# A change to a kernel

A Trainium2 kernel in raw Bass. Each change is traced through the code before it is run; then its result is given, and at the end why.

## The inputs

The reference program's inputs, by name, type and shape:

~~~text
L0_attn_x: float32 [2, 2048, 256]
L0_attn_Wq: float32 [256, 256]
L0_attn_bq: float32 [256]
L0_attn_Wk: float32 [256, 256]
L0_attn_bk: float32 [256]
L0_attn_Wv: float32 [256, 256]
L0_attn_bv: float32 [256]
L0_attn_Wo: float32 [256, 256]
L0_attn_bo: float32 [256]
L0_ffn_gamma_x: float32 [256]
L0_ffn_gamma_slot: float32 [256]
L0_ffn_slot_embeds: float32 [8, 128, 256]
L0_ffn_w1: float32 [256, 1024]
L0_ffn_w2: float32 [1024, 256]
L0_c: float32 [2, 256]
L0_wmod: float32 [256, 1536]
L1_attn_ln_gamma: float32 [256]
L1_attn_ln_beta: float32 [256]
L1_attn_W_in: float32 [256, 1160]
L1_attn_b_in: float32 [1160]
L1_attn_A_log: float32 [8]
L1_attn_D_skip: float32 [8]
L1_attn_dt_bias: float32 [8]
L1_attn_W_out: float32 [512, 256]
L1_attn_b_out: float32 [256]
L1_ffn_gate_w: float32 [16, 256]
L1_ffn_Wg: float32 [16, 512, 256]
L1_ffn_Wu: float32 [16, 512, 256]
L1_ffn_Wd: float32 [16, 256, 512]
L1_ffn_Ws_g: float32 [512, 256]
L1_ffn_Ws_u: float32 [512, 256]
L1_ffn_Ws_d: float32 [256, 512]
L1_c: float32 [2, 256]
L1_wmod: float32 [256, 1536]
~~~

## The kernel

This version passes the check below. Parts that the changes do not touch are left out, as marked.

~~~python
import concourse.bass as bass
from concourse import mybir
from contextlib import ExitStack
F32 = mybir.dt.float32
BF16 = mybir.dt.bfloat16
I32 = mybir.dt.int32
ALU = mybir.AluOpType
FR = mybir.dt.float32r
ACT = mybir.ActivationFunctionType
AX = mybir.AxisListType.X
P = 128
B, T, C = 2, 2048, 256
CH = C // P
NTB = T // P
NT = B * NTB
GT = 4
GW = GT * P
# ... lines 18 to 28 left out
    def sb(name, shape, dt=F32):
        return ctx.enter_context(nc.sbuf_tensor(name, shape, dt))
# ... lines 31 to 40 left out
def over(row, n):
    return row.unsqueeze(1).to_broadcast([row.shape[0], n, row.shape[-1]])
def exact_matmul(nc, out, ah, al, bh, bl, start, stop):
    nc.tensor.matmul(out, ah, bh, start=start, stop=False)
    nc.tensor.matmul(out, al, bh, start=False, stop=False)
# ... lines 46 to 71 left out
def attention(nc, m, w):
    scale = float(C) ** -0.5
    with ExitStack() as ctx:
        sb, ps, sem = setup(nc, ctx)
# ... lines 76 to 131 left out
        GROUPS = [(b, g) for b in range(B) for g in reversed(range(NG))]
# ... lines 133 to 161 left out
        def width(n, g):
# ... lines 163 to 254 left out
        def _(pe):
# ... lines 256 to 259 left out
            def modulation(job):
                l, b, c = MODS[job[1]]
                dst = free(job)
# ... lines 263 to 270 left out
            def key_in_query(job):
                dst = free(job)
# ... lines 273 to 294 left out
            def turn(job):
                _, p, o = job
                dst = free(job)
# ... lines 298 to 303 left out
            def query(job):
                _, p, o = job
                dst, cols = free(job), slice(slot(p) * GW, (slot(p) + 1) * GW)
# ... lines 307 to 311 left out
            def value(job):
                _, p, o = job
                dst, b = free(job), GROUPS[p][0]
# ... lines 315 to 321 left out
            def scores(n):
# ... lines 323 to 332 left out
                for g in range(blocks[n]):
                    w = width(n, g)
                    dst = pS[:, bank[n] + g * GW:bank[n] + g * GW + w]
# ... lines 336 to 344 left out
            def transposes(job):
                _, n, g = job
                dst = free(job)
# ... lines 348 to 463 left out
        def _(dve):
# ... lines 465 to 482 left out
            def key_part(p):
                dst = along[:, tile(p):tile(p) + GT]
# ... lines 485 to 489 left out
            def low(job):
# ... lines 491 to 505 left out
                elif kind == "w":
                    nc.vector.tensor_tensor(m.wqkl[:].rearrange("p k c -> p (k c)"), src, m.wqkh[:].rearrange("p k c -> p (k c)").bitcast(F32),
                                            ALU.subtract).then_inc(s["lo_done"], 1)
                elif kind == "k":
                    cols = slice(slot(p) * GW, (slot(p) + 1) * GW)
                    nc.vector.tensor_tensor(kl[:, o, cols], src, kh[:, o, cols].bitcast(F32), ALU.subtract).then_inc(s["lo_done"], 1)
                elif kind == "q":
                    nc.vector.scalar_tensor_tensor(out=ql[:, p % 2, o, :], in0=src, scalar=m.qb[:, o:o + 1], in1=qh[:, p % 2, o, :].bitcast(F32),
                                                   op0=ALU.add, op1=ALU.subtract).then_inc(s["lo_done"], 1)
                elif kind == "v":
                    t = slot(p) * GT + o * 2
                    two = lambda v: v[:, t:t + 2, :].rearrange("p t c -> p (t c)")
                    nc.vector.tensor_tensor(two(vl), src, two(vh).bitcast(F32), ALU.subtract).then_inc(s["lo_done"], 1)
                else:
                    w, r = width(p, o), prob[job] % RING
                    nc.vector.tensor_tensor(pl[:, r, 0:w], src[:, 0:w], ph[:, r, 0:w].bitcast(F32), ALU.subtract).then_inc(s["lo_done"], 1)
            def maxima(n):
# ... lines 523 to 525 left out
                for g in range(blocks[n]):
                    dve.wait_ge(s["s_ready"], blocks_to[n] + g + 1)
                    nc.vector.reduce_max(part[:, n % 2, g:g + 1], pS[:, bank[n] + g * GW:bank[n] + g * GW + width(n, g)], axis=AX).then_inc(s["part_done"], 1)
# ... lines 529 to 534 left out
                nc.vector.tensor_scalar(nmax[:, two], lifted[:, two], along[:, t:t + 1], -scale, ALU.subtract, ALU.mult).then_inc(s["nmax_done"], 1)
# ... lines 536 to 547 left out
            def stats(p):
# ... lines 549 to 555 left out
                nc.vector.tensor_tensor(tmp, st[:, :, 1], st[:, :, 4], ALU.subtract).then_inc(s["stat_a"], 1)
# ... lines 557 to 563 left out
            def weights_low(b):
                dve.wait_ge(s["v_high"], b + 1)
                nc.vector.tensor_tensor(m.wvol[:, b], wvo, m.wvoh[:, b].bitcast(F32), ALU.subtract).then_inc(s["v_low"], 1)
            def output_weights():
                dve.wait_ge(s["raw_done"], 1)
                dve.wait_ge(s["lo_done"], at["m", 1, 0] + 1)
                nc.vector.tensor_tensor(wvo, raw_wvo, over(m.mod[:, 0, GA, :], CH), ALU.mult).then_inc(s["gated"], 1)
# ... lines 571 to 627 left out
STATE, HEADS = 64, 8
INNER = 2 * C
HD = INNER // HEADS
PROJ = 2 * INNER + 2 * STATE + HEADS
ZX = 2 * INNER
DT0 = ZX + 2 * STATE
def soft_mixture(nc, m, w):
    with ExitStack() as ctx:
        sb, ps, sem = setup(nc, ctx)
# ... lines 637 to 705 left out
        def _(sp):
            sp.dma_start(gx, w["gamma_x"].partition_broadcast(P)).then_inc(s["gx_in"], 16)
# ... lines 708 to 712 left out
            def state_mods(b):
                sp.dma_start(umod[b][:], m.mod_dram[1][b, SA:GA + 1, :].partition_broadcast(P)).then_inc(s["mods_in"], 16)
                sp.dma_start(ubout[b][:], w["b_out"].partition_broadcast(P)).then_inc(s["mods_in"], 16)
# ... lines 716 to 722 left out
            sp.dma_start(uwdt, w["W_in"][:, DT0:PROJ].rearrange("(h p) n -> p h n", p=P)).then_inc(s["small_in"], 16)
            sp.dma_start(ugb, w["ln_cols"]).then_inc(s["small_in"], 16)
            sp.dma_start(ubdt, w["b_in"][DT0:PROJ].partition_broadcast(P)).then_inc(s["small_in"], 16)
            sp.dma_start(ubdt2, w["dt_bias"].partition_broadcast(P)).then_inc(s["small_in"], 16)
# ... lines 727 to 737 left out
            sp.wait_ge(s["y_ready"], B * E)
# ... lines 739 to 745 left out
        def _(pool):
            def power(n):
                b, q = n // PAIRS, n % PAIRS
                tiles = slice(b * NTB + 2 * q, b * NTB + 2 * q + 2)
                pool.wait_ge(s["u_c"], n + 1)
                nc.gpsimd.tensor_tensor(m.rstd[:, tiles], m.rstd[:, tiles], m.neghalf[:, 0:2], ALU.pow).then_inc(s["u_pow"], 1)
            def state_rows(b):
                power(b * PAIRS)
                for q in range(PAIRS):
# ... lines 755 to 761 left out
                    nc.gpsimd.tensor_tensor(h, h, over(ubout[b][:], 2), ALU.add).then_inc(s["u_add"], 1)
                    pool.wait_ge(s["u_add"], n + 1)
                    nc.gpsimd.tensor_tensor(h, h, over(umod[b][:, GA], 2), ALU.mult).then_inc(s["u_gate"], 1)
# ... lines 765 to 779 left out
        def _(dve):
            def modulate(b, g):
# ... lines 782 to 784 left out
                elif b:
                    dve.wait_ge(s["y_ready"], b * E)
                    dve.wait_ge(s["stat4"], 1)
                for k in range(GT):
                    t = b * NTB + g * GT + k
                    nc.vector.scalar_tensor_tensor(out=hg[:, g % 2, k, :], in0=m.x[:, t, :], scalar=m.mean[:, t:t + 1], in1=m.mod[:, b, CB, :],
                                                   op0=ALU.subtract, op1=ALU.mult).then_inc(s["centred"], 1)
# ... lines 792 to 809 left out
            def turned_low(b, g):
# ... lines 811 to 813 left out
                if b:
                    dve.wait_ge(s["y_ready"], b * E)
                nc.vector.tensor_tensor(xTl[:, :, cols], staged(g), xTh[:, :, cols].bitcast(F32), ALU.subtract).then_inc(s["xT_low"], 1)
# ... lines 817 to 850 left out
            def shift(b, e):
                if e == 0:
                    dve.wait_ge(s["mb_done"], (b + 1) * 2)
                nc.vector.tensor_tensor(raw[:, e], raw[:, e], top[:], ALU.subtract).then_inc(s["shifted"], 1)
            def processed(b, e):
                dve.wait_ge(s["y_ready"], b * E + e + 1)
# ... lines 857 to 867 left out
            def row_stats(b, q):
                n = b * PAIRS + q
                tiles = slice(b * NTB + 2 * q, b * NTB + 2 * q + 2)
# ... lines 871 to 873 left out
                nc.vector.tensor_tensor(tmp, st[:, :, 1], st[:, :, 4], ALU.subtract).then_inc(s["u_a"], 1)
# ... lines 875 to 881 left out
            def state_rows(b, q):
# ... lines 883 to 888 left out
                for k in range(2):
                    t = b * NTB + 2 * q + k
                    nc.vector.scalar_tensor_tensor(out=h[:, k], in0=m.x[:, t, :], scalar=m.mean[:, t:t + 1], in1=umod[b][:, CA],
                                                   op0=ALU.subtract, op1=ALU.mult).then_inc(s["u_cent"], 1)
# ... lines 893 to 910 left out
            def step_sizes(b, q):
# ... lines 912 to 914 left out
                nc.vector.tensor_tensor(m.dt[:, b * NTB + 2 * q:b * NTB + 2 * q + 2, :], pT[:, n % 2, 0:2 * HEADS].rearrange("p (t h) -> p t h", h=HEADS),
                                        over(ubdt, 2), ALU.add).then_inc(s["t_copied_d"], 1)
# ... lines 917 to 921 left out
            nc.vector.tensor_tensor(sel[:].rearrange("p k n -> p (k n)"), pL[:], seh[:].rearrange("p k n -> p (k n)").bitcast(F32),
                                    ALU.subtract).then_inc(s["e_low"], 1)
# ... lines 924 to 1004 left out
        def _(act):
# ... lines 1006 to 1012 left out
            def turned_high(b, g):
                act.wait_ge(s["xT_ready"], b * NG + g + 1)
                nc.scalar.copy(xTh[:, :, g * GW:(g + 1) * GW], staged(g)).then_inc(s["xT_high"], 1)
            def exps(b, et):
# ... lines 1017 to 1022 left out
                nc.scalar.copy(raw[:, et, :], pL[:]).then_inc(s["raw_done"], 1)
            def copy_t(b, et, g):
                n = at[b, "exp", et, g]
                act.wait_ge(s["t_ready"], n + 1)
                nc.scalar.copy(eT[g % 2], pT[:, n % 2]).then_inc(s["t_copied_a"], 1)
            def gelu(b, a, j):
                act.wait_ge(s["h_ready"], b * SH * HT + a * HT + j + 1)
                if a and j == 0:
                    act.wait_ge(s["y_ready"], b * E + a * ES)
                nc.scalar.activation(hid[:, j, :], pL[:, j % 4 * 512:(j % 4 + 1) * 512], ACT.Gelu).then_inc(s["h_done"], 1)
            def spread_tops(b, h):
                act.wait_ge(s["mb_ready"], b * 2 + h + 1)
                nc.scalar.copy(top[:, h * HALF:(h + 1) * HALF], pT[:].rearrange("p s n -> p (s n)")).then_inc(s["mb_done"], 1)
            def weights(b, e):
                act.wait_ge(s["shifted"], b * E + e + 1)
                nc.scalar.activation(raw[:, e], raw[:, e], ACT.Exp).then_inc(s["p_done"], 1)
            def state_normed(b, q):
# ... lines 1040 to 1043 left out
                for k in range(2):
                    last = nc.scalar.activation(un[b][:, q % 2, k], uh_[b][:, q % 2, k], ACT.Identity, scale=urs[:, q % 2, k:k + 1],
                                                bias=unb[:, q % 2, k:k + 1])
                last.then_inc(s["u_un"], 1)
            def state_turned(b, q):
# ... lines 1049 to 1054 left out
                for h in range(CH):
                    last = nc.scalar.activation(ug[b][:, q % 2, h, :], pT[:, i % 2, h * 2 * P:(h + 1) * 2 * P], ACT.Identity,
                                                scale=ugb[:, 0, h:h + 1], bias=ugb[:, 1, h:h + 1])
                last.then_inc(s["t_copied_a"], 1)
            act.wait_ge(s["e_ready"], 1)
            nc.scalar.copy(seh[:].rearrange("p k n -> p (k n)"), pL[:]).then_inc(s["e_high"], 1)
# ... lines 1061 to 1097 left out
        def _(pe):
# ... lines 1099 to 1137 left out
            def hidden(b, a, j):
                n = b * SH * HT + a * HT + j
                if a or j >= 4:
                    pe.wait_ge(s["h_done"], n - 3)
# ... lines 1142 to 1145 left out
            def outputs(b, et):
# ... lines 1147 to 1151 left out
                last.then_inc(s["y_ready"], 1)
# ... lines 1153 to 1199 left out
            for b in range(B):
# ... lines 1201 to 1236 left out
                pe.wait_ge(s["h_done"], b * SH * HT + HT)
# ... lines 1238 to 1250 left out
                pe.wait_ge(s["h_done"], (b + 1) * SH * HT)
# ... lines 1252 to 1271 left out
def least(v):
    return max(v, 0) if isinstance(v, int) else v
def decays(nc, m, w):
    with ExitStack() as ctx:
        sb, ps, sem = setup(nc, ctx)
        NC_ = NT * HEADS
        raw = m.dt[:].rearrange("p t h -> p (t h)")
# ... lines 1279 to 1291 stand in the diff
            sp.dma_start(neg[:], w["A_log"].partition_broadcast(P)).then_inc(s["loaded"], 16)
# ... lines 1293 to 1299 stand in the diff
            sp.wait_ge(s["v7"], 1)
            sp.dma_start(m.mod[:, :, SB:GB + 1, :].rearrange("p b m c -> p b (m c)"),
                         m.mod_dram[1][:, SB:GB + 1, :].rearrange("b m c -> b (m c)").partition_broadcast(P)).then_inc(s["mods2_in"], 16)
            sp.wait_ge(s["t_copied"], 1)
            sp.dma_start(m.cum_dram.rearrange("(a p) t -> p a t", p=P), cumT[:]).then_inc(s["loaded"], 16)
# ... lines 1305 to 1308 left out
        def _(act):
            nc.scalar.activation(a[:], raw, ACT.Abs).then_inc(s["a0"], 1)
            act.wait_ge(s["a0"], 1)
            nc.scalar.activation(e[:], a[:], ACT.Exp, scale=-1.0).then_inc(s["a1"], 1)
            act.wait_ge(s["loaded"], 16)
            nc.scalar.activation(neg[:], neg[:], ACT.Exp).then_inc(s["a2"], 1)
            act.wait_ge(s["v0"], 1)
            nc.scalar.activation(lw[:], u[:], ACT.Ln).then_inc(s["a3"], 1)
            act.wait_ge(s["win_in"], 16)
            nc.scalar.copy(m.winh[:], m.win).then_inc(s["winh"], 1)
            act.wait_ge(s["cum_ready"], 1)
            nc.scalar.activation(ecum, tiles(pc[:, 0:NC_]), ACT.Exp)
            nc.scalar.activation(m.etot[:].rearrange("p t h -> p (t h)"), pt[0:STATE, 0:NC_], ACT.Exp)
# ... lines 1322 to 1328 stand in the diff
        def _(dve):
            dve.wait_ge(s["a1"], 1)
            nc.vector.tensor_scalar_add(u[:], e[:], 1.0).then_inc(s["v0"], 1)
            dve.wait_ge(s["v0"], 1)
            nc.vector.tensor_scalar_add(d[:], u[:], -1.0).then_inc(s["v1"], 1)
# ... lines 1334 to 1348 left out
            nc.vector.scalar_tensor_tensor(out=dt, in0=tiles(raw), scalar=0.0, in1=tiles(l[:]),
# ... lines 1350 to 1352 left out
            nc.vector.scalar_tensor_tensor(out=tiles(dA[:]), in0=dt, scalar=-1.0,
                                           in1=neg[:].unsqueeze(1).to_broadcast([P, NT, HEADS]),
                                           op0=ALU.mult, op1=ALU.mult).then_inc(s["v8"], 1)
            dve.wait_ge(s["w_in"], 16)
            dve.wait_ge(s["mods_in"], 16)
            for b in range(B):
                nc.vector.scalar_tensor_tensor(out=m.wog[:, b], in0=m.wout[:], scalar=0.5, in1=over(m.mod[:, b, GA, :], INNER // P),
                                               op0=ALU.mult, op1=ALU.mult).then_inc(s["wog"], 1)
# ... lines 1361 to 1367 stand in the diff
            dve.wait_ge(s["winh"], 1)
            nc.vector.tensor_tensor(m.winl[:], m.win, m.winh[:].bitcast(F32), ALU.subtract)
# ... lines 1370 to 1378 stand in the diff
        def _(pool):
            nc.gpsimd.memset(m.upto[:], 1.0).then_inc(s["ones_set"], 1)
            nc.gpsimd.memset(m.after[:], 1.0).then_inc(s["ones_set"], 1)
            nc.gpsimd.memset(m.ones[:], 1.0).then_inc(s["ones_set"], 1)
            pool.wait_ge(s["ones_set"], 3)
# ... lines 1384 to 1388 left out
        def _(pe):
            pe.wait_ge(s["v8"], 1)
            pe.wait_ge(s["shaped"], 1)
            nc.tensor.matmul(pc[:, 0:NC_], m.upto[:], dA[:], start=True, stop=True)
            nc.tensor.matmul(psf[:, 0:NC_], m.after[:], dA[:], start=True, stop=True)
            nc.tensor.matmul(pt[0:STATE, 0:NC_], m.ones[:, 0:STATE], dA[:], start=True, stop=True).then_inc(s["cum_ready"], 1)
            pe.wait_ge(s["cum_copied"], 1)
            for k in range(2):
                last = nc.tensor.transpose(pT[:, k * P:(k + 1) * P], cum[:, k * P:(k + 1) * P], m.ident[:])
            last.then_inc(s["t_ready"], 1)
# ... lines 1399 to 1422 stand in the diff
        block = ctx.enter_context(nc.Block())
        heads = lambda t: t.rearrange("p (h d) -> p h d", h=HEADS)
        wide = lambda col, p=P: col.unsqueeze(2).to_broadcast([p, HEADS, HD])
        def jobs(eng, step):
            step(None, (0, 0), (0, 1))
# ... lines 1428 to 1435 left out
        def num(job):
            return job[0] * B + job[1]
        def after(job):
            i, b = job
            return None if b and isinstance(i, int) and i == NTB - 1 else (i + b, 1 - b)
        @block.sync
        def _(sp):
            sp.dma_start(dskip[:], w["D_skip"].partition_broadcast(P)).then_inc(s["loaded"], 16)
            def stage(i, b):
# ... lines 1445 to 1451 stand in the diff
                sp.dma_start(cs[:, b], m.cs[:, bass.ds(t, 1)].squeeze(1)).then_inc(cs_in[b], 16)
                sp.dma_start(et[:, b], m.etot[:, bass.ds(t, 1)].squeeze(1)).then_inc(cs_in[b], 16)
                sp.dma_start(cumb[:, b].rearrange("p h t -> p (h t)"),
                             m.cum_dram[bass.ds(t * HEADS, HEADS), :].rearrange("h t -> (h t)").partition_broadcast(P)).then_inc(cs_in[b], 16)
# ... lines 1456 to 1461 left out
        def _(pool):
            def products(job):
                i, b = job
                n = num(job)
                pool.wait_ge(s["xs_copied"], n + 1)
                pool.wait_ge(cs_in[b], (i + 1) * 48)
                pool.wait_ge(s["y_ready"], least(n - 1))
                nc.gpsimd.tensor_tensor(heads(dtx[:, b]), heads(xs[:, b]), wide(cs[:, b, 0]), ALU.mult).then_inc(s["dtx_done"], 1)
                pool.wait_ge(s["st_ready"], least(n - 1))
                nc.gpsimd.tensor_tensor(heads(xw[:, b]), heads(xs[:, b]), wide(cs[:, b, 1]), ALU.mult).then_inc(s["xw_done"], 1)
                pool.wait_ge(s["t2_done"], least(n - 1))
                nc.gpsimd.tensor_tensor(heads(xD[:, b]), heads(xs[:, b]), wide(dskip[:]), ALU.mult).then_inc(s["xD_done"], 1)
            def gate(job):
                i, b = job
                n = num(job)
# ... lines 1477 to 1480 left out
            def step(prev, cur, nxt):
                if nxt:
                    products(nxt)
                if cur:
                    gate(cur)
            jobs(pool, step)
        @block.scalar
        def _(act):
            def high(job):
                i, b = job
                n = num(job)
                if not (isinstance(i, int) and i == 0):
                    act.wait_ge(s["ip_ready"], n - 1)
                nc.scalar.copy(uh[:, b], m.uT[:, :, bass.ds((b * NTB + i) * P, P)]).then_inc(s["uh_done"], 1)
            def evacuate(job):
                i, b = job
# ... lines 1497 to 1503 stand in the diff
                nc.scalar.activation(th[:], pz[:], ACT.Tanh, scale=0.5).then_inc(s["th_done"], 1)
            def by_state(job):
                i, b = job
# ... lines 1507 to 1523 stand in the diff
                    n = num(prev)
                    act.wait_ge(s["yT_ready"], n + 1)
                    act.wait_ge(s["o_ready"], n)
# ... lines 1527 to 1537 stand in the diff
                n = num(job)
                dve.wait_ge(s["uh_done"], n + 1)
                if not (isinstance(i, int) and i == 0):
                    dve.wait_ge(s["ip_ready"], n - 1)
                nc.vector.tensor_tensor(ul[:, b], m.uT[:, :, bass.ds((b * NTB + i) * P, P)], uh[:, b].bitcast(F32),
                                        ALU.subtract).then_inc(s["ul_done"], 1)
            low((0, 0))
            low((0, 1))
            def gates(job):
                i, b = job
                n = num(job)
                dve.wait_ge(s["th_done"], n + 1)
                dve.wait_ge(s["yg_done"], least(n - 1))
                nc.vector.scalar_tensor_tensor(out=zr[:, b], in0=th[:], scalar=1.0, in1=pz[:],
                                               op0=ALU.add, op1=ALU.mult).then_inc(s["zr_done"], 1)
            def masked(job):
                i, b = job
# ... lines 1555 to 1568 stand in the diff
                                        yh[:].rearrange("p k t -> p (k t)").bitcast(F32), ALU.subtract).then_inc(s["yl_done"], 1)
# ... lines 1570 to 1588 stand in the diff
                    low(after(nxt))
                dve.wait_ge(s["y_ready"], n + 1)
                dve.wait_ge(s["xD_done"], n + 1)
                nc.vector.tensor_tensor(xD[:, b], py[:], xD[:, b], ALU.add).then_inc(s["t2_done"], 1)
                dve.wait_ge(s["t2_done"], n + 1)
                nc.vector.tensor_tensor(y[:, b], y[:, b], xD[:, b], ALU.add).then_inc(s["y_done"], 1)
            def finish(job):
                i, b = job
                n = num(job)
                t = bass.ds(b * NTB + i, 1)
                xt = m.x[:, t, :].squeeze(1)
                dve.wait_ge(s["o_ready"], n + 1)
                nc.vector.tensor_tensor(xt, xt, po, ALU.add).then_inc(s["x_done"], 1)
                dve.wait_ge(s["x_done"], n + 1)
                nc.vector.bn_stats(m.st[:, t, :].squeeze(1), xt)
            gates((0, 0))
# ... lines 1605 to 1611 stand in the diff
                if nxt:
                    masked(nxt)
                if prev:
                    finish(prev)
            jobs(dve, step)
        @block.tensor
        def _(pe):
            def project(job):
                i, b = job
                n = num(job)
                pe.wait_ge(s["ul_done"], n + 1)
                pe.wait_ge(s["bc_copied"], n)
                pe.wait_ge(s["zr_done"], n)
                pe.wait_ge(s["xs_copied"], n)
                for dst, o, width in ((pbc, ZX, 2 * STATE), (px, INNER, INNER), (pz, 0, INNER)):
# ... lines 1627 to 1638 stand in the diff
                pe.wait_ge(s["gm_done"], num(job))
            def correlate(job):
                i, b = job
                n = num(job)
                pe.wait_ge(s["bt_copied"], n + 1)
                nc.tensor.matmul(pbt[:, 2 * P:3 * P], bcT[:, b, 0, :], bcT[:, b, 1, :], start=True, stop=True).then_inc(s["g_ready"], 1)
# ... lines 1645 to 1648 left out
            def step(prev, cur, nxt):
                if nxt:
                    project(nxt)
                if prev:
                    i, b = prev
                    n = num(prev)
                    pe.wait_ge(s["yg_done"], n + 1)
                    pe.wait_ge(s["x_done"], n)
                    for k in range(INNER // P):
                        last = nc.tensor.transpose(pyT[:, k * P:(k + 1) * P], y[:, b, k * P:(k + 1) * P], m.ident[:])
                    last.then_inc(s["yT_ready"], 1)
                if cur:
                    i, b = cur
                    n = num(cur)
                    pe.wait_ge(s["h_done"], n)
                    pe.wait_ge(s["t1_done"], n)
                    nc.tensor.matmul(pi[:], bcT[:, b, 1, :], H[:, b], start=True, stop=True).then_inc(s["i_ready"], 1)
# ... lines 1666 to 1672 stand in the diff
                    pe.wait_ge(s["m_done"], n + 1)
                    pe.wait_ge(s["dtx_done"], n + 1)
                    pe.wait_ge(s["t2_done"], n)
                    for h in range(HEADS):
                        last = nc.tensor.matmul(py[:, h * HD:(h + 1) * HD], mt[:, h, :], dtx[:, b, h * HD:(h + 1) * HD],
                                                start=True, stop=True)
                    last.then_inc(s["y_ready"], 1)
                if nxt:
                    correlate(nxt)
                if prev:
                    i, b = prev
                    n = num(prev)
                    pe.wait_ge(s["yl_done"], n + 1)
                    for k in range(INNER // P):
                        last = exact_matmul(nc, po, yh[:, k, :], yl[:, k, :], wogh[:, b, k, :], wogl[:, b, k, :],
                                            k == 0, k == INNER // P - 1)
# ... lines 1689 to 1698 left out
def routing_scores(nc, m, w):
    with ExitStack() as ctx:
        sb, ps, sem = setup(nc, ctx)
# ... lines 1702 to 1716 left out
        def tiles(n):
            first = n % B * NTB + n // B * GT
            return slice(first, first + GT)
        @block.sync
        def _(sp):
            sp.dma_start(gw[:], w["gate_wT"].rearrange("(h p) n -> p h n", p=P)).then_inc(s["loaded"], 16)
            for dst, src in ((m.wg, w["Ws_gT"]), (m.wu, w["Ws_uT"]), (m.wd, w["Ws_dT"])):
                sp.dma_start(dst[:], src.rearrange("(h p) n -> p h n", p=P)).then_inc(s["shared_in"], 16)
            for n in range(NJ):
                sp.wait_ge(s["sc_done"], n + 1)
                sp.dma_start(m.rows.rearrange("(t p) c -> p t c", p=P)[:, tiles(n), :], hx[:, n % NBUF]).then_inc(rows_out[n % NBUF], 16)
# ... lines 1728 to 1731 left out
        def _(pool):
            st_gpsimd()
            for n in range(NJ):
                hb = hx[:, n % NBUF, :, 0:C]
                pool.wait_ge(s["scaled"], n + 1)
                nc.gpsimd.tensor_tensor(hb, hb, over(m.mod[:, n % B, SB, :], GT), ALU.add).then_inc(s["shifted"], 1)
        @block.vector
        def _(dve):
            st_vector()
            dve.wait_ge(s["stat4"], 1)
            def normalise(n):
                if n >= NBUF:
                    dve.wait_ge(rows_out[n % NBUF], n // NBUF * 16)
                for k in range(GT):
                    t = slice(tiles(n).start + k, tiles(n).start + k + 1)
                    nc.vector.tensor_scalar(hx[:, n % NBUF, k, 0:C], m.x[:, t, :].squeeze(1), m.mean[:, t], m.rstd[:, t],
                                            ALU.subtract, ALU.mult).then_inc(s["normed"], 1)
                dve.wait_ge(s["normed"], (n + 1) * GT)
                hb = hx[:, n % NBUF, :, 0:C]
                nc.vector.tensor_tensor(hb, hb, over(m.mod[:, n % B, CB, :], GT), ALU.mult).then_inc(s["scaled"], 1)
            col = lambda t, n: t[:, n % 2].unsqueeze(2).to_broadcast([P, GT, EX])
            def centre(n):
# ... lines 1754 to 1757 left out
                nc.vector.tensor_tensor(lg[:, n % 2], pl, col(mx, n), ALU.subtract).then_inc(s["lg_done"], 1)
# ... lines 1759 to 1784 left out
        def _(act):
            def copy_t(n):
                act.wait_ge(s["t_ready"], n + 1)
                nc.scalar.copy(m.hT[:, :, tiles(n).start * P:tiles(n).stop * P], pT[:, n % 2]).then_inc(s["t_copied"], 1)
            copy_t(0)
            for n in range(NJ):
# ... lines 1791 to 1795 left out
                nc.scalar.activation(ex[:, n % 2], lg[:, n % 2], ACT.Exp).then_inc(s["ex_done"], 1)
# ... lines 1797 to 1833 left out
def shared_and_choice(nc, m, w, out):
    with ExitStack() as ctx:
        sb, ps, sem = setup(nc, ctx)
# ... lines 1837 to 1839 left out
        prefix, cand, add = [sb("i_" + n, [RX, 1], I32) for n in ("prefix", "cand", "add")]
# ... lines 1841 to 1910 left out
        def _(act):
# ... lines 1912 to 1919 left out
            def places(c):
                act.wait_ge(s["R0"], (c + 1) * NTB // CHUNKS * B)
                one = merged(part(R, c)[:, :, :, 1, :])
                nc.scalar.activation(one, one, ACT.Copy, scale=lid[:]).then_inc(s["R1"], 1)
# ... lines 1924 to 1926 left out
        def _(pe):
# ... lines 1928 to 1956 left out
            def products():
# ... lines 1958 to 1964 left out
                last.then_inc(s["i_ready"], 1)
            groups(pe, group)
            pe.wait_ge(s["rows_in"], 16 * NQ)
            nc.tensor.transpose(pX, rows[:], m.ident[0:2 * RX, 0:2 * RX]).then_inc(s["x_ready"], 1)
        @block.vector
        def _(dve):
# ... lines 1971 to 1986 left out
                v.scalar_tensor_tensor(out=add[:], in0=cnt[:], scalar=float(CAP), in1=bit, op0=ALU.is_ge, op1=ALU.mult).then_inc(s["add"], 1)
# ... lines 1988 to 2030 left out
            def lists():
                dve.wait_ge(s["i_ready"], 1)
# ... lines 2033 to 2041 left out
            def group(g, i, b):
# ... lines 2043 to 2076 left out
                v.tensor_tensor(ob[:, b], po[:], over(m.mod[:, b, GB, :], GT), ALU.mult).then_inc(s["ga_done"], 1)
# ... lines 2078 to 2080 left out
def experts(nc, m, w, out):
    with ExitStack() as ctx:
        sb, ps, sem = setup(nc, ctx)
# ... lines 2084 to 2149 left out
        def _(act):
            def rows_high(i, k):
                act.wait_ge(s["t_ready"], i * 2 + k + 1)
                nc.scalar.copy(xh[:, k], pT[:]).then_inc(s["xh_done"], 1)
            def weights_high(i, k, j):
# ... lines 2155 to 2158 left out
                nc.scalar.copy(wh[:, k, j], wf[:, k, j]).then_inc(s["wh_done"], 1)
            def hidden_high(i, k, f):
# ... lines 2161 to 2164 left out
                nc.scalar.copy(hh[:, k, f], hid[:, f % 2]).then_inc(s["hh_done"], 1)
# ... lines 2166 to 2184 left out
        def _(dve):
            def rows_low(i, k):
                dve.wait_ge(s["xh_done"], i * 2 + k + 1)
                nc.vector.tensor_tensor(xl[:, k], pT[:], xh[:, k].bitcast(F32), ALU.subtract).then_inc(s["xl_done"], 1)
# ... lines 2189 to 2191 left out
            def weights_low(i, k, j):
                dve.wait_ge(s["wh_done"], (i * 2 + k) * 3 + j + 1)
                nc.vector.tensor_tensor(wl[:, k, j], wf[:, k, j], wh[:, k, j].bitcast(F32), ALU.subtract).then_inc(s["wl_done"], 1)
            def hidden_low(i, k, f):
                dve.wait_ge(s["hh_done"], (i * 2 + k) * FT + f + 1)
                nc.vector.tensor_tensor(hl[:, k, f], hid[:, f % 2], hh[:, k, f].bitcast(F32), ALU.subtract).then_inc(s["hl_done"], 1)
# ... lines 2198 to 2229 left out
        def _(pe):
            def rows(i, k):
# ... lines 2232 to 2235 left out
                for h in range(CH):
                    for t in range(NTOK):
                        last = nc.tensor.transpose(pT[:, h, t * P:(t + 1) * P], xe[:, k, t, h * P:(h + 1) * P], m.ident[:])
# ... lines 2239 to 2250 left out
            def step(i, k, last_one=False):
# ... lines 2252 to 2254 left out
                for f in range(FT):
# ... lines 2256 to 2258 left out
                    for j, dst in enumerate((pg, pu)):
                        for h in range(CH):
                            feat = slice(h * FE + f * P, h * FE + (f + 1) * P)
                            last = exact_matmul(nc, dst[:, f % 2], wh[:, k, j, feat], wl[:, k, j, feat], xh[:, k, h, :], xl[:, k, h, :],
# ... lines 2263 to 2271 left out
def program(nc, a, out):
# ... lines 2273 to 2277 left out
    with ExitStack() as ctx:
        sb, ps, sem = setup(nc, ctx)
# ... lines 2280 to 2282 left out
        m.dt = m.mod[:, 0, SB, :].rearrange("p (t h) -> p t h", h=HEADS)
        m.ident, m.mask = sb("ident", [P, P]), sb("mask", [P, 2 * P], BF16)
# ... lines 2285 to 2287 left out
        with ExitStack() as scope:
# ... lines 2289 to 2292 left out
            with ExitStack() as inner:
                sb, _, _ = setup(nc, inner)
                m.wqkh, m.wqkl = sb("wqkh", [P, CH, C], FR), sb("wqkl", [P, CH, C], FR)
                m.wvoh, m.wvol = sb("wvoh", [P, B, CH, C], FR), sb("wvol", [P, B, CH, C], FR)
# ... lines 2297 to 2301 left out
        with ExitStack() as scope:
            sb, _, _ = setup(nc, scope)
            m.cum_dram = nc.dram_tensor("cum_dram", [NT * HEADS, P], F32).ap()
            m.uT = sb("uT", [P, CH, B * T])
            m.cs = sb("cs", [P, NT, 4, HEADS])
            m.etot = sb("etot", [STATE, NT, HEADS])
            m.upto, m.after, m.ones = sb("upto", [P, P]), sb("after", [P, P]), sb("ones", [P, P])
# ... lines 2309 to 2315 stand in the diff
            decays(nc, m, a)
            state_space(nc, m, a)
        recycle(nc)
        m.rows = nc.dram_tensor("rows_dram", [B * T, ROW], F32).ap()
        with ExitStack() as scope:
# ... lines 2321 to 2326 left out
def kernel(**inputs):
# ... lines 2328 to 2343 left out
    arrays |= {n: g["L1_attn_" + n] for n in ("W_in", "b_in", "A_log", "D_skip", "dt_bias", "W_out", "b_out")}
# ... lines 2345 to 2359 left out
~~~

## The check

Each version is built for the chip and then run in the instruction-level simulator with its race detector on. The run must end, and the outputs must be finite and agree with the reference within bounds. A version can fail by a data race, a semaphore race, a deadlock, NaN or inf, wrong values, a read of memory that it has not written, or a refusal by the build. The simulator fills memory that was never written with NaN and refuses most reads of bytes that still belong to an earlier tile. The race detector takes semaphore waits and drains, with what follows from them, as order. Queue order serves between TensorE's matmuls and transposes, except in the row-tile case below; on another engine it does not order a compute instruction's write after an earlier compute instruction's read, whatever the distance. It also counts as data races, when nothing orders them, two engines on one PSUM bank and 32-partition quadrant, reads included; two matmuls from different row tiles of one tiling mode into one bank and quadrant; and two Pool instructions in which different Q7 cores both read or both write the same 16 partitions, the cores being counted from each operand's start partition. A wait on an engine's compute instruction covers its earlier compute instructions. Most reads of SBUF or PSUM bytes last written under another tensor's name are refused, padding included.

## Change 1, to the kernel above

~~~diff
--- before.py
+++ after.py
@@ -1279,13 +1279,13 @@
         a, e, u, d, z, l, lw, dA, cum = [sb("f_" + n, [P, NC_]) for n in ("a", "e", "u", "d", "z", "l", "lw", "dA", "cum")]
         neg = sb("f_neg", [P, HEADS])
         cumT = sb("f_cumT", [P, 2, P])
-        b2, bh = sb("f_b2", [2, DT0]), sb("f_bh", [2, DT0], FR)
+        b2, bh = sb("f_b2", [P, DT0]), sb("f_bh", [P, DT0], FR)
         pc, psf, pt, pT = [ps("f_" + n, [P, 512]) for n in ("pc", "psf", "pt", "pT")]
         names = ("loaded a0 a1 a2 a3 a4 v0 v1 v2 v3 v4 v5 v6 v7 v8 cum_ready cum_copied t_ready t_copied wog wogh ones_set shaped "
                  "b_in mods_in w_in win_in u_in mods2_in winh b0 b1 b2").split()
         s = {n: sem("f_" + n) for n in names}
         block = ctx.enter_context(nc.Block())
-        dt, wdt, ecum, cums = [m.cs[:, :, k, :] for k in range(4)]
+        dt, wdt, ecum, minus_cum = [m.cs[:, :, k, :] for k in range(4)]
         tiles = lambda t: t.rearrange("p (t h) -> p t h", h=HEADS)
         @block.sync
         def _(sp):
@@ -1293,7 +1293,7 @@
             sp.dma_start(m.mod[:, :, GA, :], m.mod_dram[1][:, GA, :].partition_broadcast(P)).then_inc(s["mods_in"], 16)
             sp.dma_start(m.wout[:], w["W_out"].rearrange("(h p) n -> p h n", p=P)).then_inc(s["w_in"], 16)
             sp.dma_start(m.win, w["W_in"][:, 0:DT0].rearrange("(h p) n -> p h n", p=P)).then_inc(s["win_in"], 16)
-            sp.dma_start(b2[:], w["b_in"][0:DT0].partition_broadcast(2)).then_inc(s["b_in"], 16)
+            sp.dma_start(b2[:], w["b_in"][0:DT0].partition_broadcast(P)).then_inc(s["b_in"], 16)
             for k in range(NG):
                 cols = slice(k * B * T // NG, (k + 1) * B * T // NG)
                 sp.dma_start(m.uT[:, :, cols], m.uT_dram[:, :, cols]).then_inc(s["u_in"], 16)
@@ -1322,7 +1322,7 @@
             nc.scalar.activation(z[:], psf[:, 0:NC_], ACT.Exp).then_inc(s["a4"], 1)
             act.wait_ge(s["b_in"], 16)
             nc.scalar.copy(bh[:], b2[:]).then_inc(s["b0"], 1)
-            nc.scalar.copy(m.ones2[:], m.ones[0:2, :])
+            nc.scalar.copy(m.onesr[:], m.ones[:])
             act.wait_ge(s["wog"], B)
             nc.scalar.copy(m.wogh[:], m.wog).then_inc(s["wogh"], 1)
         @block.vector
@@ -1361,7 +1361,7 @@
             dve.wait_ge(s["cum_ready"], 1)
             dve.wait_ge(s["a4"], 1)
             nc.vector.tensor_copy(cum[:], pc[:, 0:NC_]).then_inc(s["cum_copied"], 1)
-            nc.vector.tensor_copy(cums, tiles(pc[:, 0:NC_]))
+            nc.vector.tensor_scalar(minus_cum, tiles(pc[:, 0:NC_]), -1.0, None, ALU.mult)
             nc.vector.tensor_tensor(wdt, dt, tiles(z[:]), ALU.mult)
             dve.wait_ge(s["t_ready"], 1)
             nc.vector.tensor_copy(cumT[:].rearrange("p a t -> p (a t)"), pT[:, 0:2 * P]).then_inc(s["t_copied"], 1)
@@ -1370,9 +1370,9 @@
             dve.wait_ge(s["b0"], 1)
             nc.vector.tensor_tensor(b2[:], b2[:], bh[:].bitcast(F32), ALU.subtract).then_inc(s["b1"], 1)
             dve.wait_ge(s["b1"], 1)
-            nc.vector.tensor_scalar(bh[:], bh[:].bitcast(F32), m.ident[0:2, 0:1], None, ALU.mult).then_inc(s["b2"], 1)
+            nc.vector.tensor_scalar(bh[:], bh[:].bitcast(F32), m.ident[:, 0:1], None, ALU.mult).then_inc(s["b2"], 1)
             dve.wait_ge(s["b2"], 1)
-            nc.vector.scalar_tensor_tensor(out=m.bb[:], in0=b2[:], scalar=m.ident[0:2, 1:2], in1=bh[:].bitcast(F32), op0=ALU.mult, op1=ALU.add)
+            nc.vector.scalar_tensor_tensor(out=m.bb[:], in0=b2[:], scalar=m.ident[:, 1:2], in1=bh[:].bitcast(F32), op0=ALU.mult, op1=ALU.add)
             dve.wait_ge(s["wogh"], 1)
             nc.vector.tensor_tensor(m.wogl[:], m.wog, m.wogh[:].bitcast(F32), ALU.subtract)
         @block.gpsimd
@@ -1399,24 +1399,24 @@
 def state_space(nc, m, w):
     with ExitStack() as ctx:
         sb, ps, sem = setup(nc, ctx)
-        winh, winl, wogh, wogl, bb, ones2, cumb = m.winh, m.winl, m.wogh, m.wogl, m.bb, m.ones2, m.cumb
+        winh, winl, wogh, wogl, bb, onesr, cumb = m.winh, m.winl, m.wogh, m.wogl, m.bb, m.onesr, m.cumb
         dskip = sb("g_dskip", [P, HEADS])
         uh, ul = sb("g_uh", [P, B, CH, P], FR), sb("g_ul", [P, B, CH, P], FR)
         cs = sb("g_cs", [P, B, 4, HEADS])
         et = sb("g_et", [STATE, B, HEADS])
-        bc = sb("g_bc", [P, B, 2 * STATE])
-        bcT = sb("g_bcT", [STATE, B, 2, P])
+        bc = sb("g_bc", [P, B, 2, P])
+        bcT = sb("g_bcT", [P, B, 2, P])
         wide6 = sb("g_wide", [P, 6, B, INNER])
         xs, dtx, xw, xD, zr, y = [wide6[:, k] for k in range(6)]
         th = sb("g_th", [P, INNER])
         gm = sb("g_gm", [P, B, P])
-        dd, le, mt = [m.dlm[:, k] for k in range(3)]
-        H = sb("g_H", [STATE, B, INNER])
+        le, mt = m.dlm[:, 0:B], m.dlm[:, B]
+        H = sb("g_H", [P, B, INNER])
         yh, yl = sb("g_yh", [P, INNER // P, P], FR), sb("g_yl", [P, INNER // P, P], FR)
         pz, px, pbc, pbt, py, pi, pst, pyT = [ps("g_p" + n, [P, 512]) for n in ("z", "x", "bc", "bt", "y", "i", "st", "yT")]
         po = pyT[:, 0:C]
         names = ("loaded ip_ready bc_copied xs_copied th_done bt_ready bt_copied g_ready gm_done "
-                 "zr_done lcm_done le_done m_done dtx_done xw_done xD_done i_ready st_ready y_ready "
+                 "zr_done zeroed le_done m_done dtx_done xw_done xD_done i_ready st_ready y_ready "
                  "t1_done t2_done y_done hs_done h_done yg_done yT_ready yh_done yl_done o_ready x_done uh_done ul_done").split()
         s = {n: sem("g_" + n) for n in names}
         cs_in = [sem(f"g_cs_in{b}") for b in range(B)]
@@ -1445,7 +1445,7 @@
                 n = i * B + b
                 t = b * NTB + i
                 if not (isinstance(i, int) and i == 0):
-                    sp.wait_ge(s["lcm_done"], (n - 1) * HEADS)
+                    sp.wait_ge(s["le_done"], (n - 1) * HEADS)
                     sp.wait_ge(s["t1_done"], n - 1)
                     sp.wait_ge(s["hs_done"], n - 1)
                     sp.wait_ge(s["xw_done"], n - 1)
@@ -1497,7 +1497,7 @@
                 n = num(job)
                 act.wait_ge(s["ip_ready"], n + 1)
                 act.wait_ge(s["st_ready"], least(n - 1))
-                nc.scalar.copy(bc[:, b], pbc[:, 0:2 * STATE]).then_inc(s["bc_copied"], 1)
+                nc.scalar.copy(bc[:, b, :, 0:STATE], pbc[:, 0:2 * STATE].rearrange("p (k n) -> p k n", k=2)).then_inc(s["bc_copied"], 1)
                 act.wait_ge(s["xD_done"], least(n - 1))
                 nc.scalar.copy(xs[:, b], px[:]).then_inc(s["xs_copied"], 1)
                 act.wait_ge(s["zr_done"], n)
@@ -1507,17 +1507,22 @@
                 n = num(job)
                 act.wait_ge(s["bt_ready"], n + 1)
                 act.wait_ge(s["i_ready"], least(n - 1))
-                nc.scalar.copy(bcT[:, b].rearrange("p a t -> p (a t)"), pbt[0:STATE, 0:2 * P]).then_inc(s["bt_copied"], 1)
+                nc.scalar.copy(bcT[:, b].rearrange("p a t -> p (a t)"), pbt[:, 0:2 * P]).then_inc(s["bt_copied"], 1)
+            def decay(job):
+                i, b = job
+                n = num(job)
+                act.wait_ge(cs_in[b], (i + 1) * 48)
+                act.wait_ge(s["m_done"], least(n - 1))
+                for h in range(HEADS):
+                    nc.scalar.activation(le[:, b, h, :], cumb[:, b, h, :], ACT.Exp,
+                                         bias=cs[:, b, 3, h:h + 1]).then_inc(s["le_done"], 1)
             high((0, 0))
             high((0, 1))
+            decay((0, 0))
+            act.wait_ge(s["zeroed"], 1)
             evacuate((0, 0))
             by_state((0, 0))
             def step(prev, cur, nxt):
-                if cur:
-                    n = num(cur)
-                    act.wait_ge(s["lcm_done"], (n + 1) * HEADS)
-                    act.wait_ge(s["m_done"], n)
-                    nc.scalar.activation(le, dd, ACT.Exp).then_inc(s["le_done"], 1)
                 if nxt:
                     evacuate(nxt)
                 if prev:
@@ -1527,11 +1532,14 @@
                     nc.scalar.copy(yh[:].rearrange("p k t -> p (k t)"), pyT[:]).then_inc(s["yh_done"], 1)
                 if nxt:
                     by_state(nxt)
+                if nxt:
+                    decay(nxt)
                 if nxt and after(nxt):
                     high(after(nxt))
             jobs(act, step)
         @block.vector
         def _(dve):
+            nc.vector.memset(bc[:], 0.0).then_inc(s["zeroed"], 1)
             nc.vector.memset(H[:], 0.0)
             def low(job):
                 i, b = job
@@ -1555,14 +1563,6 @@
                 n = num(job)
                 dve.wait_ge(s["g_ready"], n + 1)
                 nc.vector.tensor_tensor(gm[:, b], pbt[:, 2 * P:3 * P], m.upto[:], ALU.mult).then_inc(s["gm_done"], 1)
-            def decay(job):
-                i, b = job
-                n = num(job)
-                dve.wait_ge(cs_in[b], (i + 1) * 48)
-                dve.wait_ge(s["le_done"], n)
-                for h in range(HEADS):
-                    nc.vector.tensor_scalar(dd[:, h, :], cumb[:, b, h, :], cs[:, b, 3, h:h + 1], 0.0,
-                                            ALU.subtract, ALU.min).then_inc(s["lcm_done"], 1)
             def y_low(job):
                 dve.wait_ge(s["yh_done"], num(job) + 1)
                 nc.vector.tensor_tensor(yl[:].rearrange("p k t -> p (k t)"), pyT[:],
@@ -1570,19 +1570,20 @@
             def body(job, prev, nxt):
                 i, b = job
                 n = num(job)
-                dve.wait_ge(s["le_done"], n + 1)
+                dve.wait_ge(s["le_done"], (n + 1) * HEADS)
                 dve.wait_ge(s["gm_done"], n + 1)
                 dve.wait_ge(s["y_ready"], n)
-                nc.vector.tensor_tensor(mt, le, over(gm[:, b], HEADS), ALU.mult).then_inc(s["m_done"], 1)
+                nc.vector.scalar_tensor_tensor(out=mt, in0=le[:, b], scalar=1.0, in1=over(gm[:, b], HEADS),
+                                               op0=ALU.min, op1=ALU.mult).then_inc(s["m_done"], 1)
                 dve.wait_ge(s["i_ready"], n + 1)
                 nc.vector.tensor_tensor(heads(y[:, b]), heads(pi[:]), wide(cs[:, b, 2]), ALU.mult).then_inc(s["t1_done"], 1)
                 dve.wait_ge(s["h_done"], n)
-                nc.vector.tensor_tensor(heads(H[:, b]), heads(H[:, b]), wide(et[:, b], STATE), ALU.mult).then_inc(s["hs_done"], 1)
+                nc.vector.tensor_tensor(heads(H[0:STATE, b]), heads(H[0:STATE, b]), wide(et[:, b], STATE), ALU.mult).then_inc(s["hs_done"], 1)
                 if prev:
                     y_low(prev)
                 dve.wait_ge(s["hs_done"], n + 1)
                 dve.wait_ge(s["st_ready"], n + 1)
-                nc.vector.tensor_tensor(H[:, b], H[:, b], pst[0:STATE, :], ALU.add).then_inc(s["h_done"], 1)
+                nc.vector.tensor_tensor(H[0:STATE, b], H[0:STATE, b], pst[0:STATE, :], ALU.add).then_inc(s["h_done"], 1)
                 if nxt:
                     gates(nxt)
                 if nxt and after(nxt):
@@ -1605,7 +1606,6 @@
             masked((0, 0))
             def step(prev, cur, nxt):
                 if cur:
-                    decay(cur)
                     body(cur, prev, nxt)
                 elif prev:
                     y_low(prev)
@@ -1627,12 +1627,12 @@
                     for k in range(CH):
                         exact_matmul(nc, dst[:, 0:width], uh[:, b, k, :], ul[:, b, k, :], winh[:, k, o:o + width],
                                      winl[:, k, o:o + width], k == 0, False)
-                    last = nc.tensor.matmul(dst[:, 0:width], ones2[:], bb[:, o:o + width], start=False, stop=True)
+                    last = nc.tensor.matmul(dst[:, 0:width], onesr[:], bb[:, o:o + width], start=False, stop=True)
                 last.then_inc(s["ip_ready"], 1)
             def state_rows(job):
                 i, b = job
                 for k in range(2):
-                    last = nc.tensor.transpose(pbt[0:STATE, k * P:(k + 1) * P], bc[:, b, k * STATE:(k + 1) * STATE], m.ident[:])
+                    last = nc.tensor.transpose(pbt[:, k * P:(k + 1) * P], bc[:, b, k, :], m.ident[:])
                 last.then_inc(s["bt_ready"], 1)
             def await_bc(job):
                 pe.wait_ge(s["bc_copied"], num(job) + 1)
@@ -1666,7 +1666,7 @@
                     pe.wait_ge(s["xw_done"], n + 1)
                     if nxt:
                         await_bc(nxt)
-                    nc.tensor.matmul(pst[0:STATE, :], bc[:, b, 0:STATE], xw[:, b], start=True, stop=True).then_inc(s["st_ready"], 1)
+                    nc.tensor.matmul(pst[:], bc[:, b, 0, :], xw[:, b], start=True, stop=True).then_inc(s["st_ready"], 1)
                 if nxt:
                     state_rows(nxt)
                 if cur:
@@ -2309,7 +2309,7 @@
             m.wout = sb("g_wout", [P, INNER // P, C])
             m.winh, m.winl = sb("g_winh", [P, CH, DT0], FR), sb("g_winl", [P, CH, DT0], FR)
             m.wogh, m.wogl = sb("g_wogh", [P, B, INNER // P, C], FR), sb("g_wogl", [P, B, INNER // P, C], FR)
-            m.bb, m.ones2 = sb("g_bb", [2, DT0], FR), sb("g_ones2", [2, P], FR)
+            m.bb, m.onesr = sb("g_bb", [P, DT0], FR), sb("g_onesr", [P, P], FR)
             m.dlm, m.cumb = sb("g_dlm", [P, 3, HEADS, P]), sb("g_cumb", [P, B, HEADS, P])
             m.win = m.dlm[:].rearrange("p k h t -> p (k h t)")[:, 0:CH * DT0].rearrange("p (k n) -> p k n", k=CH)
             m.wog = m.cumb[:].rearrange("p b h t -> p (b h t)").rearrange("p (b k c) -> p b k c", b=B, c=C)
~~~

### Trace

1. Hunks in order.
- decays buffers: b2 and bh go from 2 to 128 partitions; the fourth view of `m.cs` is renamed `minus_cum`.
- decays sync: b_in is broadcast to P partitions.
- decays scalar: `m.onesr` [P,P] is copied from `m.ones[:]`.
- decays vector: cs slot 3 now holds -cum; bb is built over 128 partitions with ident columns 0 and 1.
- state_space buffers: bc is [P,B,2,P], bcT and H have P partitions; le is `m.dlm[:, 0:B]`, mt is `m.dlm[:, B]`; `lcm_done` is replaced by `zeroed`.
- sync stage: waits on `le_done` instead.
- scalar: bc copy is strided, bcT copy is full height, decay moves here with Exp and bias.
- vector: bc memset, decay removed, mt uses min 1.0 then mult, H updates use 0:STATE.
- tensor: bias matmul has K=128, transposes are full, pst is full height.
- program: bb and onesr are allocated with P partitions.

2. Bias rows. Does summing 128 rows still give the bias once? bh is multiplied by `m.ident[:, 0:1]`, which is 1 only at partition 0; b2 (the low part) is multiplied by `m.ident[:, 1:2]`, 1 only at partition 1. Rows 2 to 127 are finite values times 0. The matmul with ones gives high + low. The broadcast DMA fills all 128 rows of b2 before `b_in` reaches 16. Closed.

3. `nc.scalar.copy(m.onesr[:], m.ones[:])`: are the ones written? The scalar queue waited on `cum_ready` earlier, which comes from the matmul reading `m.ones`, behind `shaped`. The lines that raise `shaped` are left out, but Pool waits `ones_set` at 3 before them. Every row read was set by a memset over [:]. Closed.

4. Space. b2, bh, bb and onesr keep their bytes per partition (4608, 4608, 4608, 512), since fewer partitions reserve the same bytes. bc grows from 2·128·4 = 1024 to 2048 bytes. The others are unchanged. Growth is 1 KiB; the visible large tensors come to about 190 KiB against about 208. No tight sum appears.

5. dlm slots. le takes slots 0 and 1, mt slot 2, of [P,3,HEADS,P]. In decays, `m.win` covers the first 2·1152 = 2304 of 3072 elements. Its readers belong to the earlier Block, and le and mt are written in a later one. The name is the same tensor. No overlap between le and mt.

6. Zero padding. Who writes bc columns 64 to 127? `memset(bc[:], 0.0).then_inc(s["zeroed"], 1)`; scalar waits `zeroed` at 1 before evacuate((0,0)), so the copy into 0:STATE follows it. PE reads bc behind `bc_copied`, hence behind the memset. The transposes give pbt rows 64 to 127 as zeros, copied to bcT in full. H is memset over [:], and the upper half is never rewritten. PE's first read of H is behind `ul_done`, a vector increment after that memset. The products in pi and the correlate matmul therefore add zeros only. pst rows 64 to 127 are zero and unread.

7. PSUM banks. pst is now written on all four quadrants; its reader is the vector add into H[0:STATE]. Before step n PE waits `h_done` at n, so the reader of n-1 is done. pbt is read by scalar (0:2P) and vector (2P:3P) in one bank: state_rows comes behind `gm_done` at num(job), and the gm read follows correlate, which waits `bt_copied`. The two reads never meet. M=128, N=512 fills one bank exactly. Closed.

8. decay counts. Job 0: `cs_in[0]` at 48, `m_done` at least(-1)=0, eight increments, le_done 8. Job 1 (nxt of the first step): cs_in[1] at 48, m_done 0. Job 2: cs_in[0] at 96, m_done 1, so the reader of le[:,0] for job 0 is finished. Job 31: m_done 30, covering job 29, which shares b=1. Vector waits `(n+1) * HEADS`: 8, 16, up to 256, as scalar issues them in job order. Closed.

9. DMA reuse. Stage n waits `le_done` at (n-1)*8; for n=2 that is 8, so job 0 has read cumb and its bias column. The other waits cover cs columns 0 to 2 and et. The increments towards 96 on `cs_in[0]` start after decay(0) passed its wait, and Pool's wait is behind `xw_done`. No semaphore race.

10. Removed waits. Vector loses its own `cs_in` wait; does it still read cs[:, b, 2] and et[:, b] in order? Body waits all eight le increments of this job, and scalar waited cs_in before them; the order follows transitively. Scalar loses `lcm_done` and `m_done` at the step's head. The overwrites afterwards each have another guard: bc by `st_ready`, xs by `xD_done`, th by `zr_done`, yh by `o_ready` (PE waited `yl_done`), bcT by `i_ready`, with correlate of the same job earlier on PE. uh is covered by `ip_ready`, behind `ul_done`. All closed.

11. Deadlock. In the step with cur=n, scalar's decay(n+1) needs m_done n, from vector body(n-1), and staged DMA n+1, needing le jobs up to n-1 and t1/hs/xw up to n-1. None depends on body(n). by_state(n+1) needs PE's state_rows, after pst(n), which needs `xw_done` and PE's earlier waits, not le(n+1). Vector body(n) needs le(n), issued one step earlier. PE's py(n) needs m_done n+1, now available without scalar's current step. At the end nxt is None and decay is skipped. No cycle.

12. Values. le[s,t] = exp(cum_t - cum_s), bias = -cum_s: the sign matches slot 3. For t ≥ s the exponent is at most about 0. For t < s it is positive, since dA is negative, and exp may grow beyond fp32 for strong decays. Does inf reach a product with 0? `op0=ALU.min` with 1.0 comes first, giving 1, then times gm, which `m.upto` has zeroed. mt is finite, equal to the earlier clamp before exp. An inf may stand in le itself; whether it occurs depends on A_log and dt_bias, which are left out. The operand inputs to exp are finite, so no NaN arises.

13. Legality. The bias is an fp32 [P,1] SBUF operand, as the Trainium skill's "ScalarE: Activation LUTs" permits for per-partition bias. mt's stt has both inputs in SBUF starting at partition 0. The tensor_scalar reads one PSUM input and writes SBUF. Transposes are 128 by 128 fp32 into pbt. Nothing illegal.

14. Weighing. No fault is certain. The riskiest new access is the unclamped Exp into le; `op0=ALU.min` closes it for the outputs, leaving only a transient inf as a residual doubt. Next is the vector's read of cs and et without its own DMA wait, closed by `dve.wait_ge(s["le_done"], (n + 1) * HEADS)`. The forecast is a pass.

Verdict before the run: it passes the check (chance of passing: 80 in 100).

### Result

The version produced NaN or inf.

~~~text
NonfiniteError: dt.float32@g_cumb_set:[[2048, 128], [1, 128]]_acted has 144 nonfinite elements, 0.87890625%
~~~

## Trying a fix

Step 12 found it: the inf it left in `le` is refused at the Exp reading `g_cumb`, 144 of one head's 128 × 128 values, 0.87890625%. `ALU.min` acts too late. The exponent needs its clamp before Exp; Relu of cum_s - cum_t keeps it on scalar and needs slot 3 positive.

~~~diff
--- before.py
+++ after.py
@@ -1286,5 +1286,5 @@
         s = {n: sem("f_" + n) for n in names}
         block = ctx.enter_context(nc.Block())
-        dt, wdt, ecum, minus_cum = [m.cs[:, :, k, :] for k in range(4)]
+        dt, wdt, ecum, cums = [m.cs[:, :, k, :] for k in range(4)]
         tiles = lambda t: t.rearrange("p (t h) -> p t h", h=HEADS)
         @block.sync
@@ -1362,5 +1362,5 @@
             dve.wait_ge(s["a4"], 1)
             nc.vector.tensor_copy(cum[:], pc[:, 0:NC_]).then_inc(s["cum_copied"], 1)
-            nc.vector.tensor_scalar(minus_cum, tiles(pc[:, 0:NC_]), -1.0, None, ALU.mult)
+            nc.vector.tensor_copy(cums, tiles(pc[:, 0:NC_]))
             nc.vector.tensor_tensor(wdt, dt, tiles(z[:]), ALU.mult)
             dve.wait_ge(s["t_ready"], 1)
@@ -1417,5 +1417,5 @@
         po = pyT[:, 0:C]
         names = ("loaded ip_ready bc_copied xs_copied th_done bt_ready bt_copied g_ready gm_done "
-                 "zr_done zeroed le_done m_done dtx_done xw_done xD_done i_ready st_ready y_ready "
+                 "zr_done zeroed lag_done le_done m_done dtx_done xw_done xD_done i_ready st_ready y_ready "
                  "t1_done t2_done y_done hs_done h_done yg_done yT_ready yh_done yl_done o_ready x_done uh_done ul_done").split()
         s = {n: sem("g_" + n) for n in names}
@@ -1446,5 +1446,5 @@
                 t = b * NTB + i
                 if not (isinstance(i, int) and i == 0):
-                    sp.wait_ge(s["le_done"], (n - 1) * HEADS)
+                    sp.wait_ge(s["le_done"], n - 1)
                     sp.wait_ge(s["t1_done"], n - 1)
                     sp.wait_ge(s["hs_done"], n - 1)
@@ -1515,6 +1515,8 @@
                 act.wait_ge(s["m_done"], least(n - 1))
                 for h in range(HEADS):
-                    nc.scalar.activation(le[:, b, h, :], cumb[:, b, h, :], ACT.Exp,
-                                         bias=cs[:, b, 3, h:h + 1]).then_inc(s["le_done"], 1)
+                    nc.scalar.activation(le[:, b, h, :], cumb[:, b, h, :], ACT.Relu, scale=-1.0,
+                                         bias=cs[:, b, 3, h:h + 1]).then_inc(s["lag_done"], 1)
+                act.wait_ge(s["lag_done"], (n + 1) * HEADS)
+                nc.scalar.activation(le[:, b], le[:, b], ACT.Exp, scale=-1.0).then_inc(s["le_done"], 1)
             high((0, 0))
             high((0, 1))
@@ -1571,5 +1573,5 @@
                 i, b = job
                 n = num(job)
-                dve.wait_ge(s["le_done"], (n + 1) * HEADS)
+                dve.wait_ge(s["le_done"], n + 1)
                 dve.wait_ge(s["gm_done"], n + 1)
                 dve.wait_ge(s["y_ready"], n)
~~~

Relu(cum_s - cum_t) is finite and at least 0, so Exp with scale -1 stays at or below 1 and equals the old clamped exponential. The eight Relus are awaited before Exp rewrites `le` in place. `le_done` now counts once per job, and both its waits follow. New risks are one more semaphore, the count of `lag_done`, and faults that the inf hid, above all in the padding to 128 partitions; the counts match the job order, so a pass is likely. Chance of passing: 85 in 100.

The patched version passed the check.

The run confirms that bounding the exponent before Exp cures the reported fault; the patched version was not run on a chip. Per job, scalar now runs eight Relus and one Exp over all heads in place of eight Exps, and slot 3 holds `cum` without the change of sign again. The values of `cum` are themselves negative, since `dA` is, so "positive" in the try can only mean the sign in front of `cum`. `op0=ALU.min` with 1.0 is now redundant. `sp.wait_ge(s["le_done"], n - 1)` orders more than needed: `cumb` and slot 3 are read by the Relus, so `lag_done` at `(n - 1) * HEADS` would serve.

## Why change 1 failed

The rule that decides the case is in the check: "NaN or inf" is a failure of its own. The error names the result of an Activation, not an output, so intermediate values count too. A minimum in a later instruction cannot take back what the Activation has already produced.

Before the change, `ALU.subtract, ALU.min` with 0.0 stood ahead of the exponential and kept its argument at or below 0.

For a chip, the code shows every oversized value capped at 1 and then multiplied by the zeros of `gm`, so likely only the checker objects (not run).

The trace in hindsight. Step 12 saw the danger and then dismissed it, and step 14 called it "only a transient inf". The minimum comes before the mask but after the Activation's write. The steps assumed that it was enough for `mt` and the outputs to be finite.

The exponent could have been bounded by arithmetic. `cum` sums over the 128 positions of a tile, and fp32 overflows above an exponent of roughly 88.7. An average decay near 0.7 per position is enough to pass that. For comparison, softplus(0) is 0.693, and the step size is further multiplied by exp(A_log), so overflow likely needs no extreme input. The input values are not printed.

Step 4's "about 190 KiB" was stated without a sum. Its 1 KiB growth of `bc` recounts correctly, from 1024 to 2048 bytes. The wait counts in step 8, up to 256, also hold for change 1; in the patched version that count belongs to `lag_done`. No second fault showed.

To carry over. When a clamp moves from before an exponential to after it, bound the exponent over masked elements too: a later minimum and mask can save the result while the stored intermediate is already inf, which this check rejects.
